# Causal masking in the attention phase: moved from the score matmuls on TensorE to a GpSimd select on the exponentiated tiles, with a new semaphore

A Trainium2 kernel in raw Bass, reviewed for correctness before it was run.

## The reference

~~~python
import numpy as np
import jax
import jax.numpy as jnp
def _softmax(x, axis=-1):
    return jax.nn.softmax(x, axis=axis)
def _gelu(x):
    return jax.nn.gelu(x, approximate=True)
def _silu(x):
    return jax.nn.silu(x)
def _sigmoid(x):
    return jax.nn.sigmoid(x)
def _layernorm(x, axis=-1, eps=1e-05):
    m = jnp.mean(x, axis=axis, keepdims=True)
    v = jnp.var(x, axis=axis, keepdims=True)
    return (x - m) / jnp.sqrt(v + eps)
def _scatter_add(tgt, idx, src, axis=0):
    return tgt.at[idx].add(src)
def _segment_sum(src, seg, n):
    return jax.ops.segment_sum(src, seg, n)
kernel_name = 'mk_lm_tower_d1_tok_ids2048_r4_aa84c8'
def setup_inputs(seed: int=0):
    np.random.seed(seed)
    _w = jnp.asarray
    def _rec_inputs():
        import jax
        import jax.numpy as jnp
        _rk = jax.random.key(seed)
        x = jax.random.randint(jax.random.fold_in(_rk, 1), (8, 1024), 0, 12564, jnp.int32)
        return x
    x = _rec_inputs()
    def _L0_tok_setup():
        import jax, jax.numpy as jnp
        import numpy as np
        import math
        VOCAB = 50257
        EMBED_DIM = 512
        N_FREQ = 64
        B, T = (8, 512)
        key = jax.random.key(seed)
        ks = jax.random.split(key, 7)
        token_ids = jax.random.randint(ks[0], (B, T), 0, VOCAB)
        init_freqs = jnp.linspace(0.01, 1.0, N_FREQ)[None, :] * jnp.ones((VOCAB, 1))
        frequencies = init_freqs + jax.random.normal(ks[1], (VOCAB, N_FREQ)) * 0.01
        phases = jax.random.normal(ks[2], (VOCAB, N_FREQ)) * 0.1
        amplitudes = jnp.ones((VOCAB, N_FREQ), dtype=jnp.float32)
        lim = 1.0 / math.sqrt(2 * N_FREQ)
        W_proj = jax.random.uniform(ks[3], (EMBED_DIM, 2 * N_FREQ), minval=-lim, maxval=lim)
        b_proj = jax.random.uniform(ks[4], (EMBED_DIM,), minval=-lim, maxval=lim)
        token_bias = jnp.zeros((VOCAB, EMBED_DIM), dtype=jnp.float32)
        return {'token_ids': token_ids, 'frequencies': frequencies, 'phases': phases, 'amplitudes': amplitudes, 'W_proj': W_proj, 'b_proj': b_proj, 'token_bias': token_bias}
    _L0_tok_all = _L0_tok_setup()
    _L0_tok_in = {k: v for k, v in _L0_tok_all.items() if k in ('frequencies', 'phases', 'amplitudes', 'W_proj', 'b_proj', 'token_bias')}
    del _L0_tok_all
    def _L0_attn_setup():
        import jax, jax.numpy as jnp
        import numpy as np
        D_MODEL = 512
        NUM_HEADS = 16
        HEAD_DIM = D_MODEL // NUM_HEADS
        SCALE = HEAD_DIM ** (-0.5)
        ALPHA = 1.0
        key = jax.random.key(seed)
        ks = jax.random.split(key, 9)
        B, T = (2, 512)
        s = 0.02
        w = lambda k: jax.random.normal(k, (D_MODEL, D_MODEL), jnp.float32) * s
        b = lambda k: jax.random.normal(k, (D_MODEL,), jnp.float32) * s
        return {'x': jax.random.normal(ks[0], (B, T, D_MODEL), jnp.float32), 'q_w': w(ks[1]), 'q_b': b(ks[2]), 'k_w': w(ks[3]), 'k_b': b(ks[4]), 'v_w': w(ks[5]), 'v_b': b(ks[6]), 'o_w': w(ks[7]), 'o_b': b(ks[8])}
    _L0_attn_all = _L0_attn_setup()
    _L0_attn_in = {k: v for k, v in _L0_attn_all.items() if k in ('q_w', 'q_b', 'k_w', 'k_b', 'v_w', 'v_b', 'o_w', 'o_b')}
    del _L0_attn_all
    def _L0_ffn_setup():
        import jax, jax.numpy as jnp
        import numpy as np
        E = 32
        K = 6
        H = 512
        I = 256
        T = 512
        CAP = 192
        SCALE = 1.5
        SWIGLU_LIMIT = 10.0
        key = jax.random.key(seed)
        ks = jax.random.split(key, 9)
        def s(k, shape, fan):
            return jax.random.normal(k, shape, jnp.float32) * fan ** (-0.5)
        return {'x': jax.random.normal(ks[0], (1, T, H), jnp.float32), 'gate_w': s(ks[1], (E, H), H), 'bias': jax.random.normal(ks[2], (E,), jnp.float32) * 0.01, 'w_gate': s(ks[3], (E, I, H), H), 'w_up': s(ks[4], (E, I, H), H), 'w_down': s(ks[5], (E, H, I), I), 'sg': s(ks[6], (I, H), H), 'su': s(ks[7], (I, H), H), 'sd': s(ks[8], (H, I), I)}
    _L0_ffn_all = _L0_ffn_setup()
    _L0_ffn_in = {k: v for k, v in _L0_ffn_all.items() if k in ('gate_w', 'bias', 'w_gate', 'w_up', 'w_down', 'sg', 'su', 'sd')}
    del _L0_ffn_all
    return {'x': x, 'L0_tok_frequencies': _L0_tok_in['frequencies'], 'L0_tok_phases': _L0_tok_in['phases'], 'L0_tok_amplitudes': _L0_tok_in['amplitudes'], 'L0_tok_W_proj': _L0_tok_in['W_proj'], 'L0_tok_b_proj': _L0_tok_in['b_proj'], 'L0_tok_token_bias': _L0_tok_in['token_bias'], 'L0_attn_q_w': _L0_attn_in['q_w'], 'L0_attn_q_b': _L0_attn_in['q_b'], 'L0_attn_k_w': _L0_attn_in['k_w'], 'L0_attn_k_b': _L0_attn_in['k_b'], 'L0_attn_v_w': _L0_attn_in['v_w'], 'L0_attn_v_b': _L0_attn_in['v_b'], 'L0_attn_o_w': _L0_attn_in['o_w'], 'L0_attn_o_b': _L0_attn_in['o_b'], 'L0_ffn_gate_w': _L0_ffn_in['gate_w'], 'L0_ffn_bias': _L0_ffn_in['bias'], 'L0_ffn_w_gate': _L0_ffn_in['w_gate'], 'L0_ffn_w_up': _L0_ffn_in['w_up'], 'L0_ffn_w_down': _L0_ffn_in['w_down'], 'L0_ffn_sg': _L0_ffn_in['sg'], 'L0_ffn_su': _L0_ffn_in['su'], 'L0_ffn_sd': _L0_ffn_in['sd']}
def reference(x, L0_tok_frequencies, L0_tok_phases, L0_tok_amplitudes, L0_tok_W_proj, L0_tok_b_proj, L0_tok_token_bias, L0_attn_q_w, L0_attn_q_b, L0_attn_k_w, L0_attn_k_b, L0_attn_v_w, L0_attn_v_b, L0_attn_o_w, L0_attn_o_b, L0_ffn_gate_w, L0_ffn_bias, L0_ffn_w_gate, L0_ffn_w_up, L0_ffn_w_down, L0_ffn_sg, L0_ffn_su, L0_ffn_sd):
    import jax
    import jax.numpy as jnp
    def _L0_tok_ref(token_ids, frequencies, phases, amplitudes, W_proj, b_proj, token_bias):
        import jax, jax.numpy as jnp
        import numpy as np
        import math
        VOCAB = 50257
        EMBED_DIM = 512
        N_FREQ = 64
        B, T = (8, 512)
        freq = frequencies[token_ids]
        phase = phases[token_ids]
        amp = amplitudes[token_ids]
        Tlen = token_ids.shape[1]
        t = jnp.arange(Tlen, dtype=jnp.float32)
        theta = 2.0 * jnp.pi * freq * t[None, :, None] + phase
        sin_c = amp * jnp.sin(theta)
        cos_c = amp * jnp.cos(theta)
        wave_repr = jnp.concatenate([sin_c, cos_c], axis=-1)
        embedded = jnp.einsum('btf,df->btd', wave_repr, W_proj) + b_proj
        return embedded + token_bias[token_ids]
    def _L0_attn_ref(x, q_w, q_b, k_w, k_b, v_w, v_b, o_w, o_b):
        import jax, jax.numpy as jnp
        import numpy as np
        D_MODEL = 512
        NUM_HEADS = 16
        HEAD_DIM = D_MODEL // NUM_HEADS
        SCALE = HEAD_DIM ** (-0.5)
        ALPHA = 1.0
        B, T, D = x.shape
        H, HD = (NUM_HEADS, HEAD_DIM)
        def proj_split(w, bias):
            y = x @ w.T + bias
            return y.reshape(B, T, H, HD).transpose(0, 2, 1, 3).reshape(B * H, T, HD)
        Q = proj_split(q_w, q_b)
        K = proj_split(k_w, k_b)
        V = proj_split(v_w, v_b)
        S = jnp.einsum('hid,hjd->hij', K, Q) * SCALE
        idx = jnp.arange(T)
        delta = idx[:, None] - idx[None, :]
        decay = jnp.where(delta < 0, 0.0, -delta.astype(jnp.float32) ** ALPHA)
        S = jnp.where(delta < 0, -jnp.inf, S) + decay
        C = jax.nn.softmax(S, axis=-1)
        attn = jnp.einsum('hij,hjd->hid', C, V)
        attn = attn.reshape(B, H, T, HD).transpose(0, 2, 1, 3).reshape(B, T, D)
        return attn @ o_w.T + o_b
    def _L0_ffn_ref(x, gate_w, bias, w_gate, w_up, w_down, sg, su, sd):
        import jax, jax.numpy as jnp
        import numpy as np
        E = 32
        K = 6
        H = 512
        I = 256
        T = 512
        CAP = 192
        SCALE = 1.5
        SWIGLU_LIMIT = 10.0
        B, S, Hd = x.shape
        h = x.reshape(-1, Hd)
        logits = h @ gate_w.T
        scores = jnp.sqrt(jax.nn.softplus(logits))
        _, topk_idx = jax.lax.top_k(scores + bias[None, :], K)
        topk_w = jnp.take_along_axis(scores, topk_idx, axis=1)
        topk_w = topk_w / jnp.sum(topk_w, axis=-1, keepdims=True)
        topk_w = topk_w * SCALE
        eid = topk_idx.reshape(-1)
        onehot = jax.nn.one_hot(eid, E, dtype=jnp.int32)
        pos = jnp.cumsum(onehot, axis=0) - 1
        pos = jnp.take_along_axis(pos, eid[:, None], axis=1)[:, 0]
        valid = pos < CAP
        pos = jnp.where(valid, pos, CAP)
        h_rep = jnp.repeat(h, K, axis=0)
        xb = jnp.zeros((E, CAP + 1, Hd), x.dtype).at[eid, pos].set(h_rep)
        g = jnp.einsum('ech,eih->eci', xb, w_gate)
        u = jnp.einsum('ech,eih->eci', xb, w_up)
        inter = jax.nn.silu(g) * u
        yb = jnp.einsum('eci,ehi->ech', inter, w_down)
        w_slot = jnp.where(valid, topk_w.reshape(-1), 0.0)
        y = yb[eid, pos] * w_slot[:, None]
        routed = y.reshape(-1, K, Hd).sum(axis=1)
        si = jax.nn.silu(h @ sg.T) * (h @ su.T)
        si = jnp.clip(si, -SWIGLU_LIMIT, SWIGLU_LIMIT)
        shared = si @ sd.T
        return (routed + shared).reshape(B, S, Hd)
    h = _L0_tok_ref(x, L0_tok_frequencies, L0_tok_phases, L0_tok_amplitudes, L0_tok_W_proj, L0_tok_b_proj, L0_tok_token_bias)
    h = h + _L0_attn_ref(_layernorm(h, axis=-1), L0_attn_q_w, L0_attn_q_b, L0_attn_k_w, L0_attn_k_b, L0_attn_v_w, L0_attn_v_b, L0_attn_o_w, L0_attn_o_b)
    h = h + _L0_ffn_ref(_layernorm(h, axis=-1), L0_ffn_gate_w, L0_ffn_bias, L0_ffn_w_gate, L0_ffn_w_up, L0_ffn_w_down, L0_ffn_sg, L0_ffn_su, L0_ffn_sd)
    return h
_drawn_inputs = setup_inputs
def setup_inputs(seed=0):
    import zlib
    import numpy as np
    out = dict(_drawn_inputs(seed))
    spreads = {'L0_tok_amplitudes': (1.0, 0.2), 'L0_tok_token_bias': (0.0, 0.1)}
    factors = {'L0_attn_q_b': 64.0, 'L0_attn_k_b': 14.194}
    for name, (base, spread) in spreads.items():
        noise = np.random.default_rng([zlib.crc32(name.encode()), seed]).standard_normal(out[name].shape)
        drawn = base * np.exp(spread * noise) if base else spread * noise
        out[name] = jnp.asarray(drawn.astype(out[name].dtype))
    for name, factor in factors.items():
        out[name] = (out[name] * factor).astype(out[name].dtype)
    return out
~~~

## The kernel before

This version passed the check below.

Parts that the change does not touch are left out, as marked.

~~~python
from contextlib import ExitStack
from dataclasses import dataclass
import concourse.bass as bass
from concourse import mybir
F32 = mybir.dt.float32
BF16 = mybir.dt.bfloat16
I32 = mybir.dt.int32
U32 = mybir.dt.uint32
ALU = mybir.AluOpType
ACT = mybir.ActivationFunctionType
AXX = mybir.AxisListType.X
EXP_LN_TABLES = "natural_log_exp_and_others"
P = 128
NB, T = 8, 1024
D = 512
DC = D // P
NF = 64
H, HD = 16, 32
G = H * HD // P
HG = H // G
NT = T // P
E, TOPK, INNER, CAP = 32, 6, 256, 192
MC = INNER // P
HALF = T // 2
SCALE = HD ** -0.5
ROUTED_SCALE = 1.5
LIMIT = 10.0
EPS = 1e-5
NROW = NF * 3 + D
XROW = D + 1 + E
TOKENS = NB * T
SLOT_T = CAP // 2
NEG = -1e30
# ... lines 34 to 50 left out
FIRST_EXPERTS = 2
# ... lines 52 to 74 left out
def shared(nc, ctx):
    def sem(name):
        return ctx.enter_context(nc.semaphore("s_" + name))
    return Shared([ctx.enter_context(nc.sbuf_tensor("a_" + n, [P, DC, D], F32)) for n in ("q_w", "k_w", "v_w")],
                  [sem(f"up_in{e}") for e in range(FIRST_EXPERTS)], [sem(f"down_in{e}") for e in range(FIRST_EXPERTS)],
                  ctx.enter_context(nc.sbuf_tensor("a_work", [P, NT * NROW], F32)), [sem(f"{n}_w_in") for n in "qkv"],
                  sem("normed_half_in"), sem("normed_in"))
TWO_PI = 6.283185307179586
ROUND = 12582912.0
# ... lines 84 to 86 left out
PI_BELOW = 3.1415925
def embed(nc, io, dram, common):
    with ExitStack() as ctx:
        def sb(name, shape, dt=F32):
            return ctx.enter_context(nc.sbuf_tensor("e_" + name, shape, dt))
        def sem(name):
            return ctx.enter_context(nc.semaphore("e_" + name))
        def ps(name):
            return ctx.enter_context(nc.psum_tensor("e_" + name, [P, 512], F32))
# ... lines 96 to 137 left out
        N_CONSTS = 4
        ANGLE_STEPS = 8
        block = ctx.enter_context(nc.Block())
        @block.sync
        def _(sp):
            sp.dma_start(index[:], io["xT"]).then_inc(index_in, 16)
            for dst, name in ((position, "c_position"), (ident, "c_ident"), (w_proj, "w_projT"), (b_proj, "b_proj")):
                sp.dma_start(dst[:], io[name]).then_inc(consts_in, 16)
            for dst, name in ((v_b, "v_b"), (b_out, "o_b"), (o_w, "o_w")):
                sp.dma_start(dst[:], io[name]).then_inc(o_w_in, 16)
            for b in range(NB):
# ... lines 149 to 157 left out
                if b == NB - 2:
                    sp.wait_ge(hidden_done, NT * (NB - 2))
                    sp.wait_ge(normed_out[0], 16 * (NB // 2 - 1))
                    first = common.normed_t()
                    sp.dma_start(first[:, :, 0:HALF], dram["normed_t"][0, :, :, 0:HALF]).then_inc(common.normed_half_in, 16)
                    sp.dma_start(first[:, :, HALF:T], dram["normed_t"][0, :, :, HALF:T]).then_inc(common.normed_in, 16)
            for k in range(3):
                sp.wait_ge(hidden_out[k], 16 * len(range(k, NB, 3)))
            for p in range(2):
                sp.wait_ge(normed_out[p], 16 * (NB // 2))
        @block.gpsimd
        def _(pool):
            def gather(b, t):
                nc.gpsimd.indirect_dma_start(
                    rows[b % 3][:, t, :], None, io["table"],
                    bass.IndirectOffsetOnAxis(ap=index[:, b * NT + t:b * NT + t + 1], axis=0)).then_inc(rows_in[b % 3], 16)
            def add_output_bias(b, t):
                pool.wait_ge(centred, NT * b + t + 1)
                nc.gpsimd.tensor_tensor(hidden[b % 3][:, t, :], hidden[b % 3][:, t, :], b_out[:],
                                        ALU.add).then_inc(residual_done, 1)
            nc.gpsimd.memset(half_pi[:], TWO_PI / 4)
            nc.gpsimd.memset(eps[:], EPS).then_inc(eps_set, 1)
            nc.gpsimd.memset(ones_b[:], 1.0)
            nc.gpsimd.memset(b_parts[:], 0.0).then_inc(ones_set, 1)
            pool.wait_ge(index_in, 16)
            for b in range(2):
                for t in range(NT):
                    gather(b, t)
            for b in range(NB + 1):
                if b == 1:
                    pool.wait_ge(b_out_done, 1)
                if 1 <= b < NB - 2:
                    pool.wait_ge(hidden_done, NT * b)
                for t in range(NT):
                    if b + 2 < NB:
# ... lines 193 to 363 left out
        def _(pe):
# ... lines 365 to 371 left out
            def project(b, t):
# ... lines 373 to 375 left out
                wait_from_1(pe, hidden_done, n - 2)
                nc.tensor.matmul(bank[:], ones_b[:], b_parts[:], start=True, stop=False)
                nc.tensor.matmul(bank[:], waves_t[b % 2][:, t, :], w_proj[:], start=False, stop=True).then_inc(hid_ps_full, 1)
            def turn(b, t):
                n = NT * b + t
# ... lines 381 to 384 left out
                for c in range(DC):
                    mm = nc.tensor.transpose(ps_tr[n % 3][:, c * P:(c + 1) * P], normed[:, t % 4, c * P:(c + 1) * P], ident[:])
                mm.then_inc(tr_ps_full, 1)
            def turn_v_b():
                pe.wait_ge(v_b_spread, 1)
                for g in range(G):
                    mm = nc.tensor.matmul(ps_tr[0][:], v_b_all[:, g, :], o_w[:, g, :], start=(g == 0), stop=(g == G - 1))
                mm.then_inc(v_b_turned, 1)
            pe.wait_ge(consts_in, 16 * N_CONSTS)
# ... lines 394 to 399 left out
                    if b < NB:
                        project(b, t)
                    if b > 0 and t > 0:
                        turn(b - 1, t - 1)
                    if t == 6 and b + 1 < NB:
                        turn_waves(b + 1)
                if b > 0:
                    turn(b - 1, NT - 1)
GROUPS = [(half, j) for half in range(2) for j in range(NT * (half + 1) // 2)]
N_GROUPS = len(GROUPS)
HALF_GROUPS = NT // 2
ROW_TILES = [(i, 0) for i in range(NT)] + [(i, 1) for i in range(NT // 2, NT)]
ITEMS = HG * N_GROUPS
RING = 6
N_PROBS = 2
N_UNUSED = HG - 1
ADDS = N_GROUPS - 2
EARLY_ADDS = HALF_GROUPS - 1
SOFT_LEAST = 2.0 ** -62
QUARTERS = 4
FINAL = G * NB
LATE_X = QUARTERS * (NB - 1)
SHIFT = 5
PROJECTIONS = [("q", 0), ("k", 0), ("q", 1), ("k", 1), ("v", 0), ("v", 1)]
N_PROJ = len(PROJECTIONS)
A, B, C = range(3)
PROJECT_AT = {0: ((2, C), (3, B), (3, C), (4, B), (7, C), (9, C)),
# ... lines 427 to 429 left out
OUT_AT = ((0, A), (0, C), (1, C), (2, B), (6, B), (7, A), (8, A), (9, A))
QUARTER = (("turn", 0), ("turn", 1), ("route", 0), ("up", 0), ("up", 1), ("place", 0), ("down", 0), ("down", 1))
QUARTER_AT = {True: ((4, A), (4, C), (5, C), (6, C), (8, C), (11, A), (11, B), (11, C)),
              False: ((4, A), (4, C), (5, C), (6, C), (8, C), (11, B), (11, B), (11, C))}
STATS_AT = {True: (2, 1), False: (0, 1)}
NORMALISE_AT = {True: (3, 1), False: (1, 1)}
SOFT_SUM_AT = {True: (7, 1), False: (6, 1)}
CHOOSE_AT = {True: (8, 1), False: (8, 1)}
COUNT_AT = {True: (10, 0), False: (10, 0)}
GATE_AT = {True: ((7, 1), (10, 1)), False: ((7, 1), (10, 1))}
RSTD_AT = {True: 3, False: 1}
SOFT_PLUS_AT = {True: 6, False: 6}
ROOT_AT = {True: 7, False: 8}
LATE_SUMS_AT, LATE_MAXIMA_AT, EARLY_SUMS_AT, EARLY_MAXIMA_AT = (1, A), (2, A), (5, A), (5, B)
PIECES = 4
LATE_INVERT, EARLY_INVERT = (1, 1, 4, 4), (6, 8, 8, 9)
LATE_MULTIPLY, EARLY_MULTIPLY = 5, 10
PRODUCT_AT = {True: (7, 10), False: (9, 11)}
N_PROLOGUE = 2 * N_PROJ + 1
# ... lines 449 to 475 left out
class Step:
# ... lines 477 to 486 left out
    def number(self, kind, arg):
        return self.base + next(n for slot in self.uses for gap in slot for k, a, n in gap if (k, a) == (kind, arg))
def batch(b, base, t=None, first=False, last=False):
    steps = []
    for g in range(G):
# ... lines 492 to 498 left out
FIRST_BATCH = batch(0, N_PROLOGUE, first=True)
AFTER_FIRST = N_PROLOGUE + uses_of(FIRST_BATCH)
PER_BATCH = uses_of(batch(1, AFTER_FIRST, t=0))
LAST_BATCH = batch(NB - 1, AFTER_FIRST + PER_BATCH * (NB - 2), t=NB - 2, last=True)
AFTER_LAST = AFTER_FIRST + PER_BATCH * (NB - 2) + uses_of(LAST_BATCH)
LATE_BANKS = 6
HALF_TILES = NT // 2
LATE = [("sums", 1, None), ("out", 1, None), ("out", 0, None), ("out", 2, None), ("out", 3, None),
# ... lines 507 to 521 left out
def attend(nc, io, dram, common):
    with ExitStack() as ctx:
        def sb(name, shape, dt=F32):
            return ctx.enter_context(nc.sbuf_tensor("a_" + name, shape, dt))
        def ps(name):
            return ctx.enter_context(nc.psum_tensor("a_" + name, [P, 512], F32))
        def sem(name):
            return ctx.enter_context(nc.semaphore("a_" + name))
        q_w, k_w, v_w = common.projections
        o_w = sb("o_w", [P, DC, D])
        sg, su = (sb(n, [P, DC, INNER]) for n in ("sg", "su"))
        sd = sb("sd", [P, MC, D])
        router_w = sb("router_w", [P, DC, E])
        q_b, k_b = sb("q_b", [P, G]), sb("k_b", [P, G])
        router_b = sb("router_b", [P, E])
        ident, ident_b = sb("ident", [P, P]), sb("ident_b", [P, P], BF16)
        ones_b = sb("ones_b", [P, P], BF16)
        ones = sb("ones", [P, HD])
        before_b, mask_b = sb("before_b", [P, P], BF16), sb("mask_b", [P, P], BF16)
        experts_row = sb("experts_row", [P, E])
        token = sb("token", [P, 2])
        decay = common.decay()
        key_shift = sb("key_shift", [P, T], BF16)
        q_t, k_t = ([sb(f"{n}_t{g}", [P, T]) for g in range(G)] for n in "qk")
        values = [sb(f"values{g}", [P, NT, P]) for g in range(G)]
        normed_t = common.normed_t()
        first_probs = [sb(f"first_probs{half}", [P, HG, HALF]) for half in range(2)]
        probs = [sb(f"probs{k}", [P, HG, HALF]) for k in range(N_PROBS)]
        attn_t = sb("attn_t", [P, G, T])
        sum_inv = [sb(f"sum_inv{half}", [P, HALF]) for half in range(2)]
        row_max = sb("row_max", [P, NT, HG, 2])
        unused = sb("unused", [P, N_UNUSED, HALF], BF16)
        max_cols = sb("max_cols", [P, NT, P], BF16)
        row_shift = [sb(f"row_shift{p}", [P, T], BF16) for p in range(2)]
        residual = [common.residual(), sb("residual1", [P, D])]
        hidden = [sb(f"hidden{j}", [P, D]) for j in range(2)]
# ... lines 558 to 617 left out
        def late_part(half):
            js = slice(half * HALF_TILES, (half + 1) * HALF_TILES)
            left = {0: q_t[2], 1: k_t[2]}
            at = {0: 0, 1: 0}
            def part_of(k, width):
                tile = left[k][:, at[k]:at[k] + NT * width].rearrange("p (j w) -> p j w", j=NT)[:, js, :]
                at[k] += NT * width
                return tile if width > 1 else tile[:, :, 0]
            sizes = [(0, 6), (0, 2), (0, 1), (0, 1), (0, 1), (0, E), (0, E), (0, E), (1, E), (1, E), (1, E), (1, 8)]
            tiles = [part_of(*size) for size in sizes]
            rest = [part_of(*size) for size in ((1, 8), (1, TOPK), (1, TOPK), (1, 1), (1, 1))]
            chosen_at = HALF_TILES * (TOPK + half) * E
            return Part(HALF_TILES, *tiles, late_top_at[:, js, :], *rest, late_is_top, late_at_top,
                        late_unused[:, chosen_at:chosen_at + HALF_TILES * E].rearrange("p (j e) -> p j e", j=HALF_TILES))
        late_parts = [late_part(half) for half in range(2)]
        consts_in, consts_made = sem("consts_in"), sem("consts_made")
        normed_half_in, normed_in = common.normed_half_in, common.normed_in
        q_w_in, k_w_in, v_w_in = common.weights_in
        tail_consts_in = sem("tail_consts_in")
        scaled = sem("scaled")
        bias_in = sem("bias_in")
        spare_in, slots_made, slots_out = sem("spare_in"), sem("slots_made"), sem("slots_out")
        dense_full, dense_free = sem("dense_full"), sem("dense_free")
        rows_full, rows_done, max_done = sem("rows_full"), sem("rows_done"), sem("max_done")
        scores_full, exp_done, attended, added = (sem(n) for n in ("scores_full", "exp_done", "attended", "added"))
        heads_taken, sums_inverted, heads_done = sem("heads_taken"), sem("sums_inverted"), sem("heads_done")
        residual_in, residual_out = ([sem(f"{n}{j}") for j in range(2)] for n in ("residual_in", "residual_out"))
        hidden_in, out_stored = ([sem(f"{n}{j}") for j in range(2)] for n in ("hidden_in", "out_stored"))
        norm_step, tail_step = sem("norm_step"), sem("tail_step")
        var_done, rstd_log, rstd_guessed, normed_done = (
            sem(n) for n in ("var_done", "rstd_log", "rstd_guessed", "normed_done"))
        gate_e_made, gate_e_done, inner_done = sem("gate_e_made"), sem("gate_e_done"), sem("inner_done")
        minus_abs_done, soft_e_done, soft_ln_done, soft_done, root_log, root_guessed = (
            sem(n) for n in ("minus_abs_done", "soft_e_done", "soft_ln_done", "soft_done", "root_log", "root_guessed"))
        late_full, late_free = ([sem(f"{n}{k}") for k in range(LATE_BANKS)] for n in ("late_full", "late_free"))
        late_in, late_step, counts_summed = sem("late_in"), sem("late_step"), sem("counts_summed")
        counted, placed, scattered, rows_free = (sem(n) for n in ("counted", "placed", "scattered", "rows_free"))
# ... lines 655 to 658 left out
        spare = rows[0][0:SLOT_T, 0, 0:2]
        before_f = probs[0][:, 0, 0:P]
        key_shift_f = attn_t[:, 0, :]
        max_cols_f = attn_t[:, 1, :].rearrange("p (i m) -> p i m", i=NT)
        N_CONSTS = len(consts) + 3
        N_MADE = 2
        FREE = 16
        SCATTERS = 16 * 2 * TOPK
        NORM_STEPS, TAIL_STEPS = 8, 35
# ... lines 668 to 673 left out
        def late(kind, arg, q=None):
            n = next(n for n, (k, a, u) in enumerate(LATE) if (k, a) == (kind, arg) and (q is None or u == q))
            k = n % LATE_BANKS
            return Use(ps_ring[k], late_full[k], late_free[k], n // LATE_BANKS)
# ... lines 678 to 683 left out
        def row_shape(k):
            i, c = ROW_TILES[k]
            return i, c, c * HALF, min((i + 1) * P, (c + 1) * HALF) - c * HALF
        def score_bank(m, h):
            return ps_ring[(2 * HG * m + h) % RING]
        def row_bank(k, h):
            return ps_ring[(2 * HG * k + HG + h) % RING]
        def probs_of(m):
            half, j = GROUPS[m]
            return first_probs[half] if j == 0 else probs[later(m) % N_PROBS]
# ... lines 694 to 703 left out
        def _(sp):
# ... lines 705 to 707 left out
            for dst, name in consts:
                sp.dma_start(dst[:], io[name]).then_inc(consts_in, 16)
            sp.dma_start(before_f, io["c_before"]).then_inc(consts_in, 16)
            sp.dma_start(key_shift_f, io["c_key_shift"]).then_inc(consts_in, 16)
            sp.dma_start(max_cols_f, io["c_max_cols"]).then_inc(consts_in, 16)
# ... lines 713 to 730 left out
            def step(st):
# ... lines 732 to 741 left out
                if st.g == G - 1 and not st.rows:
                    sp.wait_ge(scores_full, ITEMS * (FINAL - 2))
                    for i in range(NT):
                        sp.dma_start(late_hidden[i], dram["hidden"][NB - 1, tile_rows(i), :]).then_inc(late_in, 16)
# ... lines 746 to 777 left out
            sp.wait_ge(scattered, FREE + SCATTERS * (QUARTERS * NB + 1))
        @block.gpsimd
        def _(pool):
            slot_rows = dram["slots"].rearrange("e c x -> (e c) x")
            pool.sem_inc(placed, 1)
            nc.gpsimd.memset(ones_b[:], 1.0)
            nc.gpsimd.memset(ones[:], 1.0)
            nc.gpsimd.memset(rows[1][:], 0.0)
            nc.gpsimd.memset(place_i[1][:], E * CAP)
            nc.gpsimd.memset(row_max[:], NEG)
            nc.gpsimd.memset(counts_b[:], 0.0).then_inc(consts_made, 1)
            pool.wait_ge(spare_in, 16)
            pool.wait_ge(consts_made, N_MADE)
            nc.gpsimd.tensor_copy(rows[1][0:SLOT_T, :, D], spare).then_inc(slots_made, 1)
            pool.wait_ge(slots_made, 1)
            def add_probs(st, m):
                half, j, i0, width = shape(m)
                if j == 0:
                    return
                if j == 1:
                    pool.wait_ge(attended, N_GROUPS * st.s + m)
                at = slice(HALF - width, HALF)
                pool.wait_ge(exp_done, ITEMS * st.s + HG * (m + 1))
                wait_from_1(pool, added, ADDS * st.s + later(m))
                total_of = first_probs[half][:, :, at]
                nc.gpsimd.tensor_tensor(total_of, total_of, probs_of(m)[:, :, 0:width], ALU.add).then_inc(added, 1)
            def multiply_heads(s, g, half):
                heads = attn_t[:, g, half_cols(half)]
                pool.wait_ge(heads_taken, 2 * s + half + 1)
                pool.wait_ge(sums_inverted, PIECES * (2 * s + half + 1))
                nc.gpsimd.tensor_tensor(heads, heads, sum_inv[half][:], ALU.mult).then_inc(heads_done, 1)
            def scatter_one(place_i, rows, k):
                j, choice = k // TOPK, k % TOPK
                nc.gpsimd.indirect_dma_start(
                    slot_rows, bass.IndirectOffsetOnAxis(ap=place_i[:, j, choice:choice + 1], axis=0), rows[:, j, :],
                    None, bounds_check=E * CAP - 1, oob_is_err=False).then_inc(scattered, 16)
            def scatter_through(count):
                pool.wait_ge(scattered, FREE + SCATTERS * count)
            def step(st):
                for m in range(N_GROUPS):
                    if m == LATE_MULTIPLY and not st.first:
                        multiply_heads(st.s - 1, (st.g - 1) % G, 1)
                    if m == EARLY_MULTIPLY:
                        multiply_heads(st.s, st.g, 0)
                    add_probs(st, m)
                    if st.t is None:
                        continue
                    x = QUARTERS * st.t + st.g
                    if m == 0:
                        scatter_through(x)
                        pool.wait_ge(slots_out, 16 * (E + 1))
                        pool.sem_inc(rows_free, 1)
                    if m == 1:
                        wait_apart(pool, placed, x + 1, passed)
                    for k in range(2 * TOPK):
                        if m == 1 + k * (N_GROUPS - 1) // (2 * TOPK):
                            scatter_one(place_i[(st.g + 1) % 2], rows[(st.g + 1) % 2], k)
            scatter_one(place_i[1], rows[1], 0)
            for_batches(pool, step)
            scatter_through(LATE_X)
            pool.sem_inc(rows_free, 1)
            multiply_heads(FINAL - 1, G - 1, 1)
            wait_apart(pool, placed, LATE_X + 1, passed)
            for k in range(2 * TOPK):
                scatter_one(place_i[1], rows[1], k)
            for q in range(QUARTERS):
                wait_apart(pool, placed, LATE_X + q + 2, passed)
                for k in range(2 * TOPK):
                    scatter_one(late_place_i[q], late_rows[q], k)
        @block.scalar
        def _(act):
# ... lines 849 to 854 left out
            def take_projection(g, kind, half, use):
                act.wait_ge(use.full, use.n + 1)
                into, bias, scale = (q_t, q_b, SCALE) if kind == "q" else (k_t, k_b, 1.0)
                nc.scalar.activation(into[g][:, half_cols(half)], use.bank[:], ACT.Identity, bias=bias[:, g:g + 1],
                                     scale=scale).then_inc(use.free, 1)
            def soften(st, m, h):
                width = shape(m)[3]
                if h == 0 and GROUPS[m][1] > 0:
                    k = later(m) - 2
                    if k >= 0:
                        act.wait_ge(attended, N_GROUPS * st.s + group_of_later(k) + 1)
                    elif not st.first:
                        act.wait_ge(attended, N_GROUPS * (st.s - 1) + group_of_later(k + N_GROUPS - 2) + 1)
                    if k >= 0 or not st.first:
                        act.wait_ge(added, ADDS * st.s + k + 1)
                act.wait_ge(scores_full, ITEMS * st.s + HG * m + h + 1)
                nc.scalar.activation(probs_of(m)[:, h, 0:width], score_bank(m, h)[:, 0:width], ACT.Exp).then_inc(exp_done, 1)
            def take_values(g, half, use):
                act.wait_ge(use.full, use.n + 1)
                nc.scalar.activation(values[g][:, half_tiles(half), :], use.bank[:].rearrange("p (t m) -> p t m", m=P),
                                     ACT.Identity).then_inc(use.free, 1)
            def take_heads(s, g, half, outs_through=None):
                if outs_through is not None:
                    act.wait_ge(dense_full, outs_through + 1)
                act.wait_ge(attended, N_GROUPS * s + (N_GROUPS if half else HALF_GROUPS))
                nc.scalar.activation(attn_t[:, g, half_cols(half)], ps_heads[:], ACT.Identity).then_inc(heads_taken, 1)
            def take_sums(s, half, use):
# ... lines 882 to 884 left out
            def take_maxima(p, half, use):
                act.wait_ge(use.full, use.n + 1)
                nc.scalar.activation(row_shift[p][:, half_cols(half)], use.bank[:], ACT.Identity).then_inc(use.free, 1)
            def guess_rstd(x, k=here):
                act.wait_ge(var_done, x + 1)
# ... lines 890 to 927 left out
            def step(st):
                for m in range(N_GROUPS):
# ... lines 930 to 947 left out
                    take_dense(st, m, C)
            for n, (kind, half) in enumerate(PROJECTIONS * 2):
                if kind == "v":
                    take_values(n // N_PROJ, half, dense(n))
                else:
                    take_projection(n // N_PROJ, kind, half, dense(n))
            take_maxima(0, 0, dense(N_PROLOGUE - 1))
# ... lines 955 to 972 left out
            guess_root(LATE_X + 1, late_parts[1])
            soften_gate(LATE_X + 1, 0, late_inner[1], late_gate_up[1][0], late("up", 0, 1))
            soften_gate(LATE_X + 1, 1, late_inner[1], late_gate_up[1][1], late("up", 1, 1))
            soften_gate(LATE_X + 2, 0, late_inner[2], late_gate_up[2][0], late("up", 0, 2))
            soften_gate(LATE_X + 2, 1, late_inner[2], late_gate_up[2][1], late("up", 1, 2))
            soften_gate(LATE_X + 3, 0, late_inner[3], late_gate_up[3][0], late("up", 0, 3))
            soften_gate(LATE_X + 3, 1, late_inner[3], late_gate_up[3][1], late("up", 1, 3))
        @block.vector
        def _(dve):
            dve.wait_ge(consts_in, 16 * N_CONSTS)
            nc.vector.tensor_copy(ident_b[:], ident[:])
            nc.vector.tensor_copy(before_b[:], before_f)
            nc.vector.tensor_scalar(mask_b[:], before_f, NEG, None, ALU.mult)
            nc.vector.tensor_copy(key_shift[:], key_shift_f)
            nc.vector.tensor_copy(max_cols[:], max_cols_f).then_inc(consts_made, 1)
            dve.wait_ge(consts_made, N_MADE)
            def row_maxima(s, k):
                i, c, j0, width = row_shape(k)
                at = T - P - i * P + j0
                for h in range(HG):
                    if h == N_UNUSED:
                        dve.wait_ge(rows_done, ITEMS * s + HG * k + 1)
                    wait_apart(dve, rows_full, ITEMS * s + HG * k + h + 1, passed)
                    nc.vector.tensor_tensor_reduce(unused[:, (HG * k + h) % N_UNUSED, 0:width], row_bank(k, h)[:, 0:width],
                                                   decay[:, at:at + width], 1.0, NEG, ALU.add, ALU.max,
                                                   row_max[:, i, h, c:c + 1]).then_inc(rows_done, 1)
            def maxima(s, half):
                dve.wait_ge(rows_done, ITEMS * s + HG * (N_GROUPS if half else HALF_GROUPS))
                tiles = half_tiles(half)
                cols = max_cols[:, tiles, :].rearrange("p i (h d) -> p i h d", d=HD)[:, :, :, 0]
                nc.vector.tensor_tensor(cols, row_max[:, tiles, :, 0], row_max[:, tiles, :, 1], ALU.max).then_inc(max_done, 1)
            def invert_sums(half, piece, use):
                cols = slice(piece * HALF // PIECES, (piece + 1) * HALF // PIECES)
                dve.wait_ge(use.free, use.n + 1)
                nc.vector.reciprocal(sum_inv[half][:, cols], sum_inv[half][:, cols]).then_inc(sums_inverted, 1)
# ... lines 1008 to 1015 left out
            def take_stats(k, tiles, chain):
                dve.wait_ge(tail_consts_in, 16 * len(tail_consts))
                for j in range(k.n):
                    chain.done(nc.vector.bn_stats(k.stats[:, j, :], tiles[j]))
# ... lines 1020 to 1282 left out
            add_shared(late_hidden[4], late("down", 0, 2))
        @block.tensor
        def _(pe):
            def project(g, kind, half, use):
                wait_from_1(pe, use.free, use.n)
                w = {"q": q_w, "k": k_w, "v": v_w}[kind]
                if kind == "v":
                    for t in range(NT // 2):
                        tile = half * NT // 2 + t
                        for c in range(DC):
                            mm = nc.tensor.matmul(use.bank[:, t * P:(t + 1) * P], normed_t[:, c, tile * P:(tile + 1) * P],
                                                  w[:, c, g * P:(g + 1) * P], start=(c == 0), stop=(c == DC - 1))
                else:
                    for c in range(DC):
                        mm = nc.tensor.matmul(use.bank[:], w[:, c, g * P:(g + 1) * P], normed_t[:, c, half_cols(half)],
                                              start=(c == 0), stop=(c == DC - 1))
                mm.then_inc(use.full, 1)
            def row_scores(s, g, k, after_exp=None):
                i, c, j0, width = row_shape(k)
                wait_from_1(pe, rows_done, ITEMS * s + HG * k)
                for h in range(HG):
                    if h == 2 and after_exp is not None:
                        pe.wait_ge(exp_done, after_exp)
                    dims = slice(h * HD, (h + 1) * HD)
                    nc.tensor.matmul(row_bank(k, h)[:, 0:width], k_t[g][dims, i * P:(i + 1) * P],
                                     q_t[g][dims, j0:j0 + width], start=True, stop=True).then_inc(rows_full, 1)
            def turn_maxima(s, half, use):
                wait_from_1(pe, use.free, use.n)
                pe.wait_ge(max_done, 2 * s + half + 1)
                for i in range(NT // 2):
                    mm = nc.tensor.matmul(use.bank[:, i * P:(i + 1) * P], max_cols[:, half * NT // 2 + i, :], ident_b[:],
                                          start=True, stop=True)
                mm.then_inc(use.full, 1)
            def scores(st, m):
                half, j, i0, width = shape(m)
                masked = j * P == i0
                wait_from_1(pe, exp_done, ITEMS * st.s + HG * m)
                if st.first and m == 0:
                    pe.wait_ge(dense_free, N_PROLOGUE)
                if m == HALF_GROUPS:
                    pe.wait_ge(dense_free, st.number("maxima", 1) + 1)
                for h in range(HG):
                    if h == 2 and (st.rows or m < 2):
                        pe.wait_ge(rows_done, ITEMS * (st.s + 1) + (HG * m - 2 if st.rows or m == 0 else 0))
                    dims = slice(h * HD, (h + 1) * HD)
                    nc.tensor.matmul(score_bank(m, h)[:, 0:width], q_t[st.g][dims, j * P:(j + 1) * P],
                                     k_t[st.g][dims, i0:i0 + width], start=True, stop=False)
                for h in range(HG):
                    dims = slice(h * HD, h * HD + SHIFT)
                    mm = nc.tensor.matmul(score_bank(m, h)[:, 0:width], key_shift[dims, j * P:(j + 1) * P],
                                          row_shift[st.g % 2][dims, i0:i0 + width], start=False, stop=not masked)
                    if not masked:
                        mm.then_inc(scores_full, 1)
                if masked:
                    for h in range(HG):
                        nc.tensor.matmul(score_bank(m, h)[:, 0:P], mask_b[:], ident_b[:], start=False,
                                         stop=True).then_inc(scores_full, 1)
            def attend_group(s, g, m):
                half, j, i0, width = shape(m)
                if m in (0, HALF_GROUPS):
                    wait_from_1(pe, heads_taken, 2 * s + half)
                pe.wait_ge(exp_done, ITEMS * s + HG * (m + 1))
                at = slice(HALF - width, HALF)
                last_j = (half + 1) * NT // 2 - 1
                for h in range(HG):
                    dims = slice(h * HD, (h + 1) * HD)
                    mm = nc.tensor.matmul(ps_heads[dims, at], values[g][:, j, dims], probs_of(m)[:, h, 0:width],
                                          start=(j == 0), stop=(j == last_j))
                mm.then_inc(attended, 1)
            def sum_probs(s, half, use):
                wait_from_1(pe, use.free, use.n)
                pe.wait_ge(added, ADDS * s + (ADDS if half else EARLY_ADDS))
                for h in range(HG):
                    mm = nc.tensor.matmul(use.bank[h * HD:(h + 1) * HD, :], ones[:], first_probs[half][:, h, :],
                                          start=True, stop=True)
                mm.then_inc(use.full, 1)
            def out_project(t, i, use):
                wait_from_1(pe, use.free, use.n)
                pe.wait_ge(heads_done, 2 * G * t + 2 * G - (1 if i < NT // 2 else 0))
                if i == 0:
                    pe.wait_ge(tail_consts_in, 16 * len(tail_consts))
                for g in range(G):
                    mm = nc.tensor.matmul(use.bank[:], attn_t[:, g, i * P:(i + 1) * P], o_w[:, g, :],
                                          start=(g == 0), stop=(g == G - 1))
                mm.then_inc(use.full, 1)
            def turn(x, rows, j, use):
                wait_from_1(pe, use.free, use.n)
                pe.wait_ge(normed_done, 2 * x + j + 1)
                for c in range(DC):
                    mm = nc.tensor.transpose(use.bank[:, c * P:(c + 1) * P], rows[:, j, c * P:(c + 1) * P], ident[:])
                mm.then_inc(use.full, 1)
            def route(tiles, use):
                wait_from_1(pe, use.free, use.n)
                for n, (rows_t, j) in enumerate(tiles):
                    for c in range(DC):
                        mm = nc.tensor.matmul(use.bank[:, n * E:(n + 1) * E], rows_t[:, c, j * P:(j + 1) * P],
                                              router_w[:, c, :], start=(c == 0), stop=(c == DC - 1))
                mm.then_inc(use.full, 1)
# ... lines 1381 to 1483 left out
DEEP = 4
def experts(nc, io, dram, common):
    with ExitStack() as ctx:
        def sb(name, shape, dt=F32):
            return ctx.enter_context(nc.sbuf_tensor("x_" + name, shape, dt))
        def sem(name):
            return ctx.enter_context(nc.semaphore("x_" + name))
# ... lines 1491 to 1501 left out
        ps_turn, ps_y = ([ctx.enter_context(nc.psum_tensor(f"x_{n}{k}", [P, 512], F32)) for k in range(2)]
                         for n in ("ps_turn", "ps_y"))
        ps_up = [[ctx.enter_context(nc.psum_tensor(f"x_ps_up{p}{m}", [P, 512], F32)) for m in range(MC)] for p in range(2)]
# ... lines 1505 to 1607 left out
        def _(dve):
            def take_marks(e, p, times):
                dve.wait_ge(rows_in[p], 16 * times)
                wait_from_1(dve, added, 32 * (e - DEEP + 1))
                nc.vector.tensor_copy(weight[p][:].unsqueeze(2), rows[p][:, :, bass.ds(D + 1 + e, 1)])
                nc.vector.tensor_copy(index[p][:], rows[p][:, :, D]).then_inc(marks_done, 1)
            def gate(e, p):
                chain = Chain(dve, gate_step, 3 * MC * e)
# ... lines 1616 to 1648 left out
        @block.gpsimd
        def _(pool):
            def add(e, p, known):
                wait_apart(pool, y_done, 2 * (e + 1), passed)
                wait_apart(pool, added, 32 * e, passed)
                for j in range(2):
                    nc.gpsimd.indirect_dma_start(
                        io["out"], bass.IndirectOffsetOnAxis(ap=index[p][:, j:j + 1], axis=0), y[p][:, j, :],
                        None, compute_op=ALU.add).then_inc(added, 16)
            for_experts(pool, add)
            pool.wait_ge(added, 32 * E)
def build(nc, io):
    dram = {
        "hidden": nc.dram_tensor("d_hidden", (NB, T, D), F32, kind="Internal").ap(),
        "normed_t": nc.dram_tensor("d_normed_t", (NB, P, DC, T), F32, kind="Internal").ap(),
        "slots": nc.dram_tensor("d_slots", (E, CAP, XROW), F32, kind="Internal").ap(),
# ... lines 1665 to 1713 left out
def kernel(**inputs):
# ... lines 1715 to 1718 left out
    io = {name: nc.dram_tensor(name, v.shape, mybir.dt.from_np(v.dtype), kind="ExternalInput").ap()
          for name, v in arrays.items()}
    io["out"] = nc.dram_tensor("out", (TOKENS + CAP, D), F32, kind="ExternalOutput").ap()
# ... lines 1722 to 1725 left out
~~~

## The change

The change removes the extra bf16 mask matmuls that added a large negative number to each diagonal score tile before the exponential. GpSimd now zeroes the entries of later keys with `affine_select`, in place on the probabilities, once ScalarE has written them. A new semaphore `masked` counts the masked groups, eight per step, and TensorE's `attend_group` and the pool's own `add_probs` wait on it. This shortens TensorE's work per step and frees `mask_b`.

~~~diff
--- before.py
+++ after.py
@@ -408,8 +408,9 @@
 GROUPS = [(half, j) for half in range(2) for j in range(NT * (half + 1) // 2)]
 N_GROUPS = len(GROUPS)
 HALF_GROUPS = NT // 2
 ROW_TILES = [(i, 0) for i in range(NT)] + [(i, 1) for i in range(NT // 2, NT)]
+MASKED = [m for m, (half, j) in enumerate(GROUPS) if j * P >= half * HALF]
 ITEMS = HG * N_GROUPS
 RING = 6
 N_PROBS = 2
 N_UNUSED = HG - 1
@@ -536,9 +537,9 @@
         router_b = sb("router_b", [P, E])
         ident, ident_b = sb("ident", [P, P]), sb("ident_b", [P, P], BF16)
         ones_b = sb("ones_b", [P, P], BF16)
         ones = sb("ones", [P, HD])
-        before_b, mask_b = sb("before_b", [P, P], BF16), sb("mask_b", [P, P], BF16)
+        before_b = sb("before_b", [P, P], BF16)
         experts_row = sb("experts_row", [P, E])
         token = sb("token", [P, 2])
         decay = common.decay()
         key_shift = sb("key_shift", [P, T], BF16)
@@ -638,9 +639,10 @@
         bias_in = sem("bias_in")
         spare_in, slots_made, slots_out = sem("spare_in"), sem("slots_made"), sem("slots_out")
         dense_full, dense_free = sem("dense_full"), sem("dense_free")
         rows_full, rows_done, max_done = sem("rows_full"), sem("rows_done"), sem("max_done")
-        scores_full, exp_done, attended, added = (sem(n) for n in ("scores_full", "exp_done", "attended", "added"))
+        scores_full, exp_done, attended, added, masked = (
+            sem(n) for n in ("scores_full", "exp_done", "attended", "added", "masked"))
         heads_taken, sums_inverted, heads_done = sem("heads_taken"), sem("sums_inverted"), sem("heads_done")
         residual_in, residual_out = ([sem(f"{n}{j}") for j in range(2)] for n in ("residual_in", "residual_out"))
         hidden_in, out_stored = ([sem(f"{n}{j}") for j in range(2)] for n in ("hidden_in", "out_stored"))
         norm_step, tail_step = sem("norm_step"), sem("tail_step")
@@ -789,16 +791,24 @@
             pool.wait_ge(spare_in, 16)
             pool.wait_ge(consts_made, N_MADE)
             nc.gpsimd.tensor_copy(rows[1][0:SLOT_T, :, D], spare).then_inc(slots_made, 1)
             pool.wait_ge(slots_made, 1)
+            def mask_later_keys(st, m):
+                if m not in MASKED:
+                    return
+                pool.wait_ge(exp_done, ITEMS * st.s + HG * (m + 1))
+                probs_at = probs_of(m)[:, :, 0:P]
+                nc.gpsimd.affine_select(probs_at, probs_at, [[0, HG], [1, P]], ALU.is_ge, 0.0, base=0,
+                                        channel_multiplier=-1).then_inc(masked, 1)
             def add_probs(st, m):
                 half, j, i0, width = shape(m)
                 if j == 0:
                     return
                 if j == 1:
                     pool.wait_ge(attended, N_GROUPS * st.s + m)
                 at = slice(HALF - width, HALF)
                 pool.wait_ge(exp_done, ITEMS * st.s + HG * (m + 1))
+                pool.wait_ge(masked, len(MASKED) * st.s + sum(1 for k in MASKED if k <= m))
                 wait_from_1(pool, added, ADDS * st.s + later(m))
                 total_of = first_probs[half][:, :, at]
                 nc.gpsimd.tensor_tensor(total_of, total_of, probs_of(m)[:, :, 0:width], ALU.add).then_inc(added, 1)
             def multiply_heads(s, g, half):
@@ -818,8 +828,9 @@
                     if m == LATE_MULTIPLY and not st.first:
                         multiply_heads(st.s - 1, (st.g - 1) % G, 1)
                     if m == EARLY_MULTIPLY:
                         multiply_heads(st.s, st.g, 0)
+                    mask_later_keys(st, m)
                     add_probs(st, m)
                     if st.t is None:
                         continue
                     x = QUARTERS * st.t + st.g
@@ -981,9 +992,8 @@
         def _(dve):
             dve.wait_ge(consts_in, 16 * N_CONSTS)
             nc.vector.tensor_copy(ident_b[:], ident[:])
             nc.vector.tensor_copy(before_b[:], before_f)
-            nc.vector.tensor_scalar(mask_b[:], before_f, NEG, None, ALU.mult)
             nc.vector.tensor_copy(key_shift[:], key_shift_f)
             nc.vector.tensor_copy(max_cols[:], max_cols_f).then_inc(consts_made, 1)
             dve.wait_ge(consts_made, N_MADE)
             def row_maxima(s, k):
@@ -1314,9 +1324,8 @@
                                           start=True, stop=True)
                 mm.then_inc(use.full, 1)
             def scores(st, m):
                 half, j, i0, width = shape(m)
-                masked = j * P == i0
                 wait_from_1(pe, exp_done, ITEMS * st.s + HG * m)
                 if st.first and m == 0:
                     pe.wait_ge(dense_free, N_PROLOGUE)
                 if m == HALF_GROUPS:
@@ -1328,21 +1337,19 @@
                     nc.tensor.matmul(score_bank(m, h)[:, 0:width], q_t[st.g][dims, j * P:(j + 1) * P],
                                      k_t[st.g][dims, i0:i0 + width], start=True, stop=False)
                 for h in range(HG):
                     dims = slice(h * HD, h * HD + SHIFT)
-                    mm = nc.tensor.matmul(score_bank(m, h)[:, 0:width], key_shift[dims, j * P:(j + 1) * P],
-                                          row_shift[st.g % 2][dims, i0:i0 + width], start=False, stop=not masked)
-                    if not masked:
-                        mm.then_inc(scores_full, 1)
-                if masked:
-                    for h in range(HG):
-                        nc.tensor.matmul(score_bank(m, h)[:, 0:P], mask_b[:], ident_b[:], start=False,
-                                         stop=True).then_inc(scores_full, 1)
+                    nc.tensor.matmul(score_bank(m, h)[:, 0:width], key_shift[dims, j * P:(j + 1) * P],
+                                     row_shift[st.g % 2][dims, i0:i0 + width], start=False,
+                                     stop=True).then_inc(scores_full, 1)
             def attend_group(s, g, m):
                 half, j, i0, width = shape(m)
                 if m in (0, HALF_GROUPS):
                     wait_from_1(pe, heads_taken, 2 * s + half)
-                pe.wait_ge(exp_done, ITEMS * s + HG * (m + 1))
+                if m in MASKED:
+                    pe.wait_ge(masked, len(MASKED) * s + MASKED.index(m) + 1)
+                else:
+                    pe.wait_ge(exp_done, ITEMS * s + HG * (m + 1))
                 at = slice(HALF - width, HALF)
                 last_j = (half + 1) * NT // 2 - 1
                 for h in range(HG):
                     dims = slice(h * HD, (h + 1) * HD)
~~~

## The check

The check is the build for the chip, then a run in the instruction-level simulator with its race detector on. The run must end, and the outputs must be finite and agree with the reference within bounds. The ways it can end:

A. it passes
B. a data race: two accesses to the same memory (SBUF, PSUM or DRAM) that nothing orders, a PSUM bank conflict among them
C. a semaphore race: a wait that different increments can meet, or an increment or clear that is not ordered with a wait and can change what the wait sees
D. deadlock or hang: instructions wait on each other for ever, whether the build finds the cycle, the simulator stops, or the run times out
E. NaN or inf turns up in an output or on the way
F. wrong values: finite, but they differ from the reference by more than the check allows
G. a read of memory that was never written or still holds another tile's data, or an access out of bounds
H. the build refuses the kernel: no space, an operand or instruction that the hardware rules do not allow, or a check of the builder such as low-precision accumulation
I. the chip stops the program with an error

## The review, before the run

**Select geometry: safe.** Score tiles hold keys on partitions and rows `i` on columns, because `q_t[...j...]` is stationary and `k_t[...i0...]` is moving. The select's value is `-p + col`, kept when `>= 0`, so `i >= j` survives and the diagonal stays. Pattern `[[0, HG], [1, P]]` matches `probs_of(m)[:, :, 0:P]`. `MASKED` is [0,1,2,3,8,9,10,11], the same groups as the old `j * P == i0`. Their diagonal block starts at column 0.

**Counts: safe.** There are eight increments per step over 32 steps, 256 in all. The last PE wait is 8·31 + 7 + 1 = 256. In `add_probs`, m=1 needs 8s+2, m=5 needs 8s+4 and m=11 needs 8s+8. Each is met by selects already issued on the pool. Only the pool increments `masked`.

**Ordering on the probabilities: safe.**
- The pool waits `exp_done` for all four heads before the select. PE waits `masked`, so it is also behind the exponentials, including columns beyond P.
- The pool's add waits `masked` itself, which covers the lack of a barrier between Q7 cores.
- `first_probs[0]` is selected at m=0. The first add into it, at m=1, waits `attended`.
- ACT reuses `probs[k]` only after `attended` and `added`, both of which follow the select.

**PSUM: safe.** The shift matmul now has `stop=True` and increments `scores_full` once per head, so there are still HG per group. Bank reuse still rests on `exp_done` and `rows_done`.

**Deadlock: some doubt.** PE's attend now waits on the pool's current position.
- At m=5 the pool waits for the previous step's inversions, but the next masked group is 8.
- At m=10 it waits for early inversions that DVE does by slot 9.
- At m=1 it waits `placed` after mask(1), so group 2 depends on the previous quarter's placing. That place matmul is at slot 11 of the previous step. DVE's own slot for it is in lines not shown.
- No cycle is visible.

**Build: low risk.** The select is fp32, in SBUF, with no PSUM operand. One semaphore is added and one bf16 tile removed. The displayed uses of `mask_b` are all gone.

**Numerics: the place that deserves the least trust.** The old code added `mask_b` (NEG) in PSUM before `ACT.Exp`, so later keys became exp(−1e30) = 0. Now the exponential runs on the raw value:

`nc.scalar.activation(probs_of(m)[:, h, 0:width], score_bank(m, h)[:, 0:width], ACT.Exp)`

- The `key_shift` × `row_shift` matmul supplies decay and row maximum. It must give j − i − max_i for every allowed pair. It is a plain product of a key factor and a row factor, so it continues linearly past the diagonal instead of clamping.
- A later key therefore gets a positive decay: j − i reaches 127 in every diagonal tile.
- max_i comes from `row_maxima`, which evidently takes the causal maximum using `decay`. It knows nothing of later keys and does not bring them down.
- Scaled scores are of order one. The projected part of q and k has standard deviation about 0.02·√512 ≈ 0.45, and the enlarged biases have about 1.28 and 0.28.
- The corner argument is therefore about 127 plus or minus a few units. fp32 exp overflows above about 88.7, so entries with j − i beyond roughly 90 to 95 become +inf. This happens in every head from the first group (s=0, m=0).

The select replaces those entries rather than multiplying them, and both PE and the add wait for it. If only final outputs were examined, the result would be finite and correct. An inf is nevertheless written to SBUF by the activation and read by the select. A simulator that demands finite values on the way stops at the first diagonal exponential. Clamping the argument, or keeping the mask before the exponential, would close this.

A 17%, B 3%, C 2%, D 7%, E 64%, F 3%, G 1%, H 3%, I 0%.

Forecast: E

## The result

The version produced NaN or inf.

~~~text
NonfiniteError: dt.float32@a_ps_ring0_set:[[512, 128], [1, 512]]_acted has 771 nonfinite elements, 1.17645263671875%
~~~

## Why

**The fault.** The change removes the only step that pushed later keys far down before the exponential. Earlier, each masked group ended, for each head, with a matmul of `mask_b[:]` and `ident_b[:]` into the first P columns of the head's scores, and only that matmul raised `scores_full`. The later keys' scores were then near −1e30, and the exponential made them 0.

Now the shift matmul closes the group with `stop=True` and raises `scores_full` itself. ScalarE then runs

`nc.scalar.activation(probs_of(m)[:, h, 0:width], score_bank(m, h)[:, 0:width], ACT.Exp)`

on unmasked values. The zeroing comes later: `mask_later_keys` waits for `exp_done` before its `affine_select`.

**The arithmetic.** The score tile has keys j on partitions and rows i on columns. The shift is a matrix product of a key factor and a row factor over `SHIFT` = 5 rows, so it cannot stop at the diagonal. For allowed pairs it must add j − i less the row maximum. For later keys in the diagonal block the j − i in the same expression is positive, up to 127. Scores are of order one, and fp32 exp overflows above about 88.7.

In a 128 × 128 block, j − i = d occurs 128 − d times. Pairs with d ≥ 90 number 38·39/2 = 741, and pairs with d ≥ 89 number 39·40/2 = 780. The tool counts 771, between the two. That is 771/65536 = 1.17645%, the printed share of a [128, 512] tile.

**The place.** `score_bank(m, h)` is `ps_ring[(2 * HG * m + h) % RING]`, or (8m + h) mod 6. Width-512 tiles in ring 0 come from (m, h) = (0, 0), (5, 2), (6, 0) and (8, 2). Groups 5 and 6 hold only earlier keys, where j − i is negative, so (0, 0) and (8, 2) remain. The first is the very first exponential of step 0. The message does not print the step, but in code order this one comes first. The suffix `_acted` fits the activation's result, ahead of the select.

**What in the change matters.** Removing the mask matmul, with `stop=True` and `scores_full` moved to the shift matmul, causes the failure. The `masked` semaphore, its waits in `attend_group` and `add_probs`, and the select come after the overflow and can neither cause nor prevent it.

**Smallest repair (not run as such).** Restore `mask_b`, its `tensor_scalar`, and the mask matmul ahead of `scores_full`, as in the earlier version, which passed. That cures it, because later keys enter `ACT.Exp` near −1e30 and give 0. The select and `masked` are then redundant and can go, provided that `attend_group` waits on `exp_done` for every group again and the `masked` wait in `add_probs` goes with them. GpSimd cannot mask the scores in place, since it has no PSUM access. Clamping the argument before the exponential would also bound it, but no line shown does so (not run).

**Not settled.** The run ended at this check. It does not show whether the `masked` counts, the new dependence of TensorE on the pool's position, or the select's geometry hold through a whole run. It does not show whether final outputs would have been right.

## On a chip

Perhaps none in the output. The Trainium skill's page "ScalarE: Activation LUTs" says exp overflows far positive, so large or infinite values would land in SBUF, but TensorE and the add wait for `masked`, so by the code they read those entries only after the select. Whether `affine_select` replaces an infinity cleanly on hardware rests on nothing shown.

## The review in hindsight

The review chose E and named the cause. The deciding step was the numerics item: the shift is "a plain product of a key factor and a row factor, so it continues linearly past the diagonal instead of clamping", followed by comparing 127 with 88.7. It also placed the failure at the first diagonal exponential, which fits the bank index, the count of 771 and the order of the code; the index and the count alone would also fit (8, 2).

Its range for the overflow, "roughly 90 to 95", looks a little high: in the one tile reported, the count matches a sharp edge at 89 to 90. Its statement that the inf is "read by the select" was not reached in the run, which stopped on the activation's result. Its claim that the final outputs would be finite and correct also has no run behind it.

## What to carry to other kernels

When a causal mask moves from before an exponential to after it, work out the largest argument that the exponential now sees, including at positions to be discarded. A linear decay built as a short matrix product of a row factor and a key factor is not clamped at the diagonal and keeps growing past it, and a row maximum taken over allowed keys does not bound the rest. fp32 exp overflows near 88.7, so a 128-wide diagonal block with unit slope is enough when the scores are of order one. A later select does not undo the non-finite intermediate that the simulator checks.
